# A change to a kernel

A Trainium2 kernel in raw Bass. Each change is traced through the code before it is run; then its result is given, and at the end why.

## The inputs

From the reference program:

~~~python
kernel_name = 'mk_xattn_ffn_d4_seqx_r8_b258b1'
~~~

The reference program's inputs, by name, type and shape:

~~~text
x: float32 [8, 128, 256]
ctx_2048: float32 [8, 128, 256]
L0_ffn_gate_w: float32 [8, 256]
L0_ffn_w13: float32 [8, 512, 256]
L0_ffn_w2: float32 [8, 256, 256]
L0_ffn_sw1: float32 [256, 256]
L0_ffn_sw2: float32 [256, 256]
L0_ffn_sw3: float32 [256, 256]
L0_ffn_expert_bias: float32 [8]
L1_ffn_w1: float32 [1024, 256]
L1_ffn_g1: float32 [256]
L1_ffn_w2: float32 [1024, 256]
L1_ffn_g2: float32 [256]
L1_ffn_w3: float32 [256, 1024]
L1_ffn_g3: float32 [1024]
L2_xattn_ln_w: float32 [256]
L2_xattn_ln_b: float32 [256]
L2_xattn_wq: float32 [2048, 256]
L2_xattn_wq_scale: float32 []
L2_xattn_q_in_scale: float32 [256]
L2_xattn_wqx: float32 [2048, 256]
L2_xattn_wqx_scale: float32 []
L2_xattn_qx_in_scale: float32 [256]
L2_xattn_wk: float32 [1024, 256]
L2_xattn_wk_scale: float32 []
L2_xattn_k_in_scale: float32 [256]
L2_xattn_wv: float32 [1024, 256]
L2_xattn_wv_scale: float32 []
L2_xattn_v_in_scale: float32 [256]
L2_xattn_w_kv_x: float32 [2048, 256]
L2_xattn_qln_w: float32 [128]
L2_xattn_qln_b: float32 [128]
L2_xattn_kln_w: float32 [128]
L2_xattn_kln_b: float32 [128]
L2_xattn_qxln_w: float32 [128]
L2_xattn_qxln_b: float32 [128]
L2_xattn_kxln_w: float32 [128]
L2_xattn_kxln_b: float32 [128]
L2_xattn_wproj: float32 [256, 4096]
L2_xattn_proj_w_scale: float32 []
L2_xattn_proj_in_scale: float32 []
L2_xattn_proj_smooth: float32 [4096]
L2_ffn_positions: int32 [2, 128]
L2_ffn_ln1_w: float32 [256]
L2_ffn_ln2_w: float32 [256]
L2_ffn_q_w: float32 [3072, 256]
L2_ffn_kv_w: float32 [4160, 256]
L2_ffn_o_w: float32 [256, 2048]
L2_ffn_gate_w: float32 [16, 256]
L2_ffn_w1: float32 [16, 352, 256]
L2_ffn_w2: float32 [16, 256, 176]
L2_ffn_sh_gu_w: float32 [704, 256]
L2_ffn_sh_down_w: float32 [256, 352]
L3_xattn_Wq: float32 [256, 2048]
L3_xattn_Wk: float32 [256, 2048]
L3_xattn_Wv: float32 [256, 2048]
L3_xattn_Wo: float32 [2048, 256]
L3_ffn_w_gate: float32 [704, 256]
L3_ffn_w_up: float32 [704, 256]
L3_ffn_w_down: float32 [256, 704]
L3_ffn_up_reorder_index: int32 [256]
L3_ffn_down_reorder_index: int32 [704]
~~~

## The kernel

This version passes the check below. Parts that the changes do not touch are left out, as marked.

~~~python
from contextlib import ExitStack
import numpy as np
import concourse.bass as bass
from concourse import mybir
ALU = mybir.AluOpType
ACT = mybir.ActivationFunctionType
AX = mybir.AxisListType
F32 = mybir.dt.float32
BF16 = mybir.dt.bfloat16
I32 = mybir.dt.int32
U16 = mybir.dt.uint16
P = 128
B = 8
D = 256
KC = D // P
STAGES = range(7)
NH = 16
HD = 128
QUADS = NH // 4
# ... lines 20 to 64 left out
def is_zero(b):
    return isinstance(b, int) and b == 0
# ... lines 67 to 77 left out
    def __init__(self, eng, sem, base=0):
        self.eng, self.sem, self.base, self.n = eng, sem, base, 0
# ... lines 80 to 88 left out
class Pool:
# ... lines 90 to 93 left out
    def sb(self, name, shape, dt=F32):
        return self.stack.enter_context(self.nc.sbuf_tensor(f"{self.prefix}_{name}", shape, dt))
    def ps(self, name, shape, dt=F32):
        return self.stack.enter_context(self.nc.psum_tensor(f"{self.prefix}_{name}", shape, dt))
    def sem(self, name):
        sem = self.stack.enter_context(self.nc.semaphore(f"{self.prefix}_{name}"))
        self.sems.append(sem)
        return sem
# ... lines 102 to 127 left out
def mx_round(nc, order, m, src, dst):
# ... lines 129 to 132 left out
    order.mark(dve.tensor_scalar(m.magic[:, :].bitcast(I32), src.bitcast(I32), EXPONENT, None, ALU.bitwise_and))
    order.step(dve.tensor_reduce(m.amax[:, :], blocks(src), AX.X, ALU.max, apply_absolute_value=True))
# ... lines 135 to 139 left out
    order.step(dve.scalar_tensor_tensor(out=blocks(m.magic[:, :]), in0=blocks(m.magic[:, :]), scalar=GRID,
                                        in1=spread(m.least[:, :]), op0=ALU.mult, op1=ALU.max))
    order.step(dve.tensor_tensor(m.sum[:, :], src, m.magic[:, :], ALU.add))
# ... lines 143 to 145 left out
def normalise_all(nc, G, T, out, eps=1e-5):
# ... lines 147 to 162 left out
    T.stats = T.sb("stats", [P, B, 6])
    T.mv = T.sb("mv", [P, B, 2])
    T.ve = T.sb("ve", [P, B])
    T.rstd = T.sb("rstd", [P, B])
    T.var_ready = T.sem("var_ready")
    T.rstd_ready = T.sem("rstd_ready")
    T.ln_ready = T.sem("ln_ready")
# ... lines 170 to 173 left out
def stage_setup(nc, G, A):
    with ExitStack() as ctx:
        T = Pool(nc, ctx, "setup")
        zeroed = T.sem("zeroed")
        made = T.sem("made")
        with nc.Block() as block:
            @block.sync
            def _(sp):
                sp.dma_start(G.x[:, :, :], A["x"].rearrange("b s d -> s b d")).then_inc(G.loaded, 16)
                sp.dma_start(G.ctx[:, :, :], A["ctx_2048"].rearrange("b s d -> s b d")).then_inc(G.loaded, 16)
                sp.dma_start(G.ctxT[:, :, :, :], A["ctxT"].rearrange("(c p) b s -> p c b s", p=P)).then_inc(G.loaded, 16)
                sp.wait_ge(G.loaded, 48)
# ... lines 186 to 196 left out
def stage_l0_xattn(nc, G, A):
    with ExitStack() as ctx:
        T = Pool(nc, ctx, "l0a")
# ... lines 200 to 212 left out
        order = T.sem("order")
# ... lines 214 to 218 left out
        with nc.Block() as block:
# ... lines 220 to 223 left out
            def _(dve):
# ... lines 225 to 255 left out
                def step(b, u, next_one):
# ... lines 257 to 261 left out
                    if not is_zero(b):
# ... lines 263 to 329 left out
def stage_l0_ffn(nc, G, A):
    with ExitStack() as ctx:
        T = Pool(nc, ctx, "l0f")
# ... lines 333 to 345 left out
        wq = [T.sb(f"wq{u}", [P, 2, D], BF16) for u in range(2)]
# ... lines 347 to 352 left out
        before = T.sb("before", [P, E0, E0])
# ... lines 354 to 371 left out
        loaded, order, prep_order, token_order = T.sem("loaded"), T.sem("order"), T.sem("prep_order"), T.sem("token_order")
# ... lines 373 to 376 left out
        xT_turned, xT_ready = T.sem("xT_turned"), T.sem("xT_ready")
# ... lines 378 to 387 left out
        with nc.Block() as block:
            @block.sync
            def _(sp):
                sp.dma_start(gateT[:, :, :], A["L0_gateT"].rearrange("(c p) e -> p c e", p=P)).then_inc(loaded, 16)
                sp.dma_start(sw1T[:, :, :], A["L0_sw1T"].rearrange("(c p) e -> p c e", p=P)).then_inc(loaded, 16)
                sp.dma_start(sw3T[:, :, :], A["L0_sw3T"].rearrange("(c p) e -> p c e", p=P)).then_inc(loaded, 16)
                sp.dma_start(sw2T[:, :, :], A["L0_sw2T"].rearrange("(c p) e -> p c e", p=P)).then_inc(loaded, 16)
                sp.dma_start(ebias[:, :], A["L0_ffn_expert_bias"].rearrange("(a e) -> a e", a=1).to_broadcast([P, E0]))\
                    .then_inc(loaded, 16)
                w13 = A["L0_ffn_w13"].rearrange("e (t r p) d -> (e t) p r d", p=P, r=2)
                w2 = A["L0_ffn_w2"].rearrange("e (t r p) d -> (e t) p r d", p=P, r=2)
                def rows(source):
                    def body(n, u):
                        wait(sp, wq_ready, n - 1 if source is w13 else n + PAIRS13 - 1)
                        src = source[bass.ds(n, 1)] if not isinstance(n, int) else source[n:n + 1]
                        sp.dma_start(wrow[u][:, :, :], src.rearrange("a p r d -> p (a r) d"))\
# ... lines 404 to 428 left out
            def _(dve):
                T.order = o = Order(dve, order)
                normalise_all(nc, G, T, xf)
                for g in range(2 * KC):
                    dve.wait_ge(xT_turned, g + 1)
                    c, half = divmod(g, 2)
                    nc.vector.tensor_copy(xfT[:, c, half * 512:(half + 1) * 512], psA[g][:, :]).then_inc(xT_ready, 1)
                dve.wait_ge(scores_ready, 1)
                dve.wait_ge(loaded, 80)
# ... lines 438 to 465 left out
                def prep(n, u):
# ... lines 467 to 469 left out
                    mx_round(nc, o, mx, wrow[u][:, :, :].rearrange("p r d -> p (r d)"),
                             wq[u][:, :, :].rearrange("p r d -> p (r d)")).then_inc(wq_ready, 1)
# ... lines 472 to 496 left out
                def step(b, u, next_one):
                    if next_one:
                        quantise_tokens(b + 1, 1 - u)
                    if not is_zero(b):
# ... lines 501 to 544 left out
            def _(pe):
# ... lines 546 to 552 left out
                pe.wait_ge(loaded, 80)
                pe.wait_ge(xT_ready, 2 * KC)
# ... lines 555 to 575 left out
                def prep(n, u):
                    pe.wait_ge(wq_ready, n + 1)
                    wait(pe, wT_ready, n)
                    for r in range(2):
                        for c in range(KC):
                            last = nc.tensor.transpose(psW[:, r, c, :], wq[u][:, r, c * P:(c + 1) * P], G.identb[:, :])
# ... lines 582 to 629 left out
def stage_l1_xattn(nc, G, A):
    with ExitStack() as ctx:
        T = Pool(nc, ctx, "l1a")
        HEADS = 8
        HD = P // HEADS
# ... lines 635 to 650 left out
        order, parity_made, zeroed, vs_made, ks_ready = (
            T.sem("order"), T.sem("parity_made"), T.sem("zeroed"), T.sem("vs_made"), T.sem("ks_ready"))
# ... lines 653 to 656 left out
        scale = HD ** -0.5
# ... lines 658 to 661 left out
        with nc.Block() as block:
            @block.gpsimd
            def _(pool):
# ... lines 665 to 667 left out
                for h in range(HEADS):
                    nc.gpsimd.affine_select(out=pcol[:, h:h + 1].bitcast(F32), in_=G.ones[:, 0:1],
                                            compare_op=ALU.is_ge, fill=0.0, base=-HD * h, pattern=[[0, 1]],
# ... lines 671 to 673 left out
                for h in range(HEADS):
                    nc.gpsimd.affine_select(out=pcol[:, h:h + 1].bitcast(F32), in_=pcol[:, h:h + 1].bitcast(F32),
                                            compare_op=ALU.is_ge, fill=0.0, base=HD * (h + 1) - 1, pattern=[[0, 1]],
# ... lines 677 to 748 left out
            def _(act):
                act.wait_ge(zeroed, 1)
                for s in range(2):
                    heads = lambda t: t.rearrange("p c b (g s k) -> p (c b) g s k", s=2, k=HD)[:, :, :, s, :]
# ... lines 753 to 813 left out
def stage_l1_ffn(nc, G, A, W):
    with ExitStack() as ctx:
        T = Pool(nc, ctx, "l1f")
# ... lines 817 to 862 left out
        order, first_order, second_order, loaded, summed, totals = (
            T.sem("order"), T.sem("first_order"), T.sem("second_order"), T.sem("loaded"), T.sem("summed"), T.sem("totals"))
# ... lines 865 to 875 left out
        with nc.Block() as block:
            @block.sync
            def _(sp):
                for j, (name, chunks) in enumerate((("L1_w1T", KC), ("L1_w2T", KC), ("L1_w3T", HC))):
                    sp.dma_start(w[j][:, :].rearrange("p (c o) -> p c o", c=chunks),
                                 A[name].rearrange("(c p) o -> p c o", p=P)).then_inc(loaded, 16)
                sp.dma_start(g12[:, 0, :], row(A["L1_ffn_g1"], D)).then_inc(loaded, 16)
                sp.dma_start(g12[:, 1, :], row(A["L1_ffn_g2"], D)).then_inc(loaded, 16)
                sp.dma_start(g3[:, :], row(A["L1_ffn_g3"], H1)).then_inc(loaded, 16)
                sp.wait_ge(loaded, 96)
# ... lines 886 to 901 left out
            def _(dve):
                T.order = o = Order(dve, order)
                normalise_all(nc, G, T, xn)
                dve.wait_ge(loaded, 96)
# ... lines 906 to 977 left out
                def step(b, u, next_one):
                    gate(b, u)
                    if not is_zero(b):
# ... lines 981 to 1061 left out
    def __init__(self, T, scale, rep=1, name="", psS=None, psT=None, psO=None):
# ... lines 1063 to 1067 left out
        self.probs = [T.sb(f"{name}probs{u}", [P, 4, P]) for u in range(2)]
        self.pT = T.sb(f"{name}pT", [P, 4, P])
        self.psS = psS or T.ps(f"{name}psS", [P, 4, P])
        self.psT = psT or T.ps(f"{name}psT", [P, 4, P])
        self.psO = psO or T.ps(f"{name}psO", [P, 4, P])
        self.scores_ready, self.max_taken, self.bias_ready, self.probs_ready = (
            T.sem(f"{name}scores_ready"), T.sem(f"{name}max_taken"), T.sem(f"{name}bias_ready"),
            T.sem(f"{name}probs_ready"))
        self.inverted, self.normed, self.turned, self.pT_ready, self.o_ready = (
            T.sem(f"{name}inverted"), T.sem(f"{name}normed"), T.sem(f"{name}turned"), T.sem(f"{name}pT_ready"),
            T.sem(f"{name}o_ready"))
    def maxima(self, nc, dve, n, s):
        dve.wait_ge(self.scores_ready, n + 1)
        nc.vector.tensor_reduce(self.nmax[:, s, :], self.psS[:, :, :], AX.X, ALU.max, negate=True)\
            .then_inc(self.max_taken, 1)
        dve.wait_ge(self.max_taken, n + 1)
        nc.vector.tensor_scalar(self.bias[:, s, :], self.nmax[:, s, :], self.scale, None, ALU.mult)\
            .then_inc(self.bias_ready, 1)
    def normalise(self, nc, dve, n, s):
        dve.wait_ge(self.probs_ready, n + 1)
        nc.vector.reciprocal(self.rtotal[:, s, :], self.total[:, s, :]).then_inc(self.inverted, 1)
        dve.wait_ge(self.inverted, n + 1)
        nc.vector.tensor_tensor(self.probs[s][:, :, :], self.probs[s][:, :, :],
                                self.rtotal[:, s, :].unsqueeze(2).to_broadcast([P, 4, P]), ALU.mult)\
            .then_inc(self.normed, 1)
    def exponentials(self, nc, act, n, s):
        act.wait_ge(self.bias_ready, n + 1)
        wait(act, self.turned, n - 1)
        for j in range(4):
            last = nc.scalar.activation(self.probs[s][:, j, :], self.psS[:, j, :], ACT.Exp,
                                        bias=self.bias[:, s, j:j + 1], scale=self.scale,
                                        accum_out=self.total[:, s, j:j + 1])
        last.then_inc(self.probs_ready, 1)
    def copy_turned(self, nc, act, n):
        act.wait_ge(self.turned, n + 1)
        nc.scalar.copy(self.pT[:, :, :], self.psT[:, :, :]).then_inc(self.pT_ready, 1)
    def scores(self, nc, pe, n, qT, kT, i, mask=None, ident=None):
        wait(pe, self.probs_ready, n)
        if mask is not None:
            nc.tensor.matmul(self.psS[:, :, :], ident, mask, start=True, stop=False)
        for j in range(4):
            h = 4 * i + j
            last = nc.tensor.matmul(self.psS[:, j, :], qT[:, h, :], kT[:, h // self.rep, :],
                                    start=mask is None, stop=mask is None or j == 3)
        last.then_inc(self.scores_ready, 1)
    def turn(self, nc, pe, n, s, ident):
        pe.wait_ge(self.normed, n + 1)
        wait(pe, self.pT_ready, n)
        for j in range(4):
            last = nc.tensor.transpose(self.psT[:, j, :], self.probs[s][:, j, :], ident)
        last.then_inc(self.turned, 1)
    def values(self, nc, pe, n, v, i, o_free, o_count):
        pe.wait_ge(self.pT_ready, n + 1)
        wait(pe, o_free, o_count)
        for j in range(4):
            h = 4 * i + j
            last = nc.tensor.matmul(self.psO[:, j, :], v[:, h // self.rep, :], self.pT[:, j, :],
                                    start=True, stop=True)
        last.then_inc(self.o_ready, 1)
def attention_16(nc, G, A, prefix, weights, scale, causal, residual, rms_w=None, eps=1e-6):
    with ExitStack() as ctx:
        T = Pool(nc, ctx, prefix)
        wq, wk, wv = (T.sb(n, [P, KC, NH * HD]) for n in ("wq", "wk", "wv"))
        wo = T.sb("wo", [P, NH, D])
        tokens = residual
        alloc_norm(T)
        if causal:
            lnw = T.sb("lnw", [P, D])
            square = T.sb("square", [P, D])
            ss, vrms, rrms = T.sb("ss", [P, B]), T.sb("vrms", [P, B]), T.sb("rrms", [P, B])
            mask = T.sb("mask", [P, 4, P], BF16)
        xr = T.sb("xr", [P, D])
        xT = [T.sb(f"xT{u}", [P, KC, P]) for u in range(2)]
        cT = xT if causal else [T.sb(f"cT{u}", [P, KC, P]) for u in range(2)]
        qT = [T.sb(f"qT{u}", [P, NH, P]) for u in range(2)]
        kT = [T.sb(f"kT{u}", [P, NH, P]) for u in range(2)]
        v = [T.sb(f"v{u}", [P, NH, HD]) for u in range(2)]
        oT = T.sb("oT", [P, 2, 4, P])
        at = Attention(T, scale)
        psQ = [T.ps(f"psQ{u}", [P, 4, P]) for u in range(3)]
        psY = T.ps("psY", [P, D])
        psX = T.ps("psX", [P, KC, P])
        ln_loaded, wo_loaded = T.sem("ln_loaded"), T.sem("wo_loaded")
        loaded, order, x_ready, x_turned, xT_ready = (
            T.sem("loaded"), T.sem("order"), T.sem("x_ready"), T.sem("x_turned"), T.sem("xT_ready"))
        q_done, k_done, v_done, q_ready, k_ready, v_ready = (
            T.sem("q_done"), T.sem("k_done"), T.sem("v_done"), T.sem("q_ready"), T.sem("k_ready"), T.sem("v_ready"))
        oT_ready, oT_used, added, mask_made = (
            T.sem("oT_ready"), T.sem("oT_used"), T.sem("added"), T.sem("mask_made"))
        squared, ms_ready, rrms_ready, cT_ready = (
            T.sem("squared"), T.sem("ms_ready"), T.sem("rrms_ready"), T.sem("cT_ready"))
        with nc.Block() as block:
            @block.sync
# ... lines 1161 to 1173 stand in the diff
                rstd_all(nc, G, T)
                if causal:
                    nc.gpsimd.memset(mask[:, :, :], 0.0).then_inc(mask_made, 1)
                    pool.wait_ge(mask_made, 1)
                    nc.gpsimd.affine_select(out=mask[:, :, :], in_=mask[:, :, :], compare_op=ALU.is_ge,
                                            fill=-1e9 / scale, base=0, pattern=[[0, 4], [-1, P]],
                                            channel_multiplier=1).then_inc(mask_made, 1)
                    pool.wait_ge(ms_ready, 1)
                    nc.gpsimd.tensor_tensor(rrms[:, :], vrms[:, :], G.minus_half[:, 0:B], ALU.pow)\
                        .then_inc(rrms_ready, 1)
                else:
                    def body(b, u):
                        wait(pool, v_done, QUADS * (b - 1))
                        nc.gpsimd.tensor_copy(cT[u][:, :, :], G.ctxT[:, :, b, :]).then_inc(cT_ready, 1)
                    per_sequence(pool, body)
            @block.vector
            def _(dve):
                T.order = o = Order(dve, order)
                normalise_all(nc, G, T, tokens if causal else None)
                if causal:
                    dve.wait_ge(ln_loaded, 16)
                    dve.wait_ge(squared, B)
                    nc.vector.tensor_scalar(vrms[:, :], ss[:, :], 1.0 / D, eps, ALU.mult, ALU.add).then_inc(ms_ready, 1)
                    dve.wait_ge(rrms_ready, 1)
                def scale_tokens(b):
                    wait(dve, x_turned, b)
                    if causal:
                        nc.vector.scalar_tensor_tensor(out=xr[:, :], in0=tokens[:, b, :],
                                                       scalar=rrms[:, bass.ds(b, 1)], in1=lnw[:, :],
                                                       op0=ALU.mult, op1=ALU.mult).then_inc(x_ready, 1)
                    else:
                        nc.vector.tensor_scalar(xr[:, :], tokens[:, b, :], column(T.mv, b, 0), column(T.rstd, b),
                                                ALU.subtract, ALU.mult).then_inc(x_ready, 1)
                def copy_tokens(b, u):
                    dve.wait_ge(x_turned, b + 1)
                    wait(dve, v_done, QUADS * (b - 1))
                    nc.vector.tensor_copy(xT[u][:, :, :], psX[:, :, :]).then_inc(xT_ready, 1)
                def prepare(b, u):
                    scale_tokens(b)
                    copy_tokens(b, u)
                def project(b, u, i):
                    dve.wait_ge(v_done, QUADS * b + i + 1)
                    nc.vector.tensor_copy(v[u][:, 4 * i:4 * i + 4, :], psQ[2][:, :, :]).then_inc(v_ready, 1)
                def copy_values(b, u, i):
                    n = QUADS * b + i
                    dve.wait_ge(at.o_ready, n + 1)
                    wait(dve, oT_used, n - 1)
                    nc.vector.tensor_copy(oT[:, i % 2, :, :], at.psO[:, :, :]).then_inc(oT_ready, 1)
                def add(b):
                    dve.wait_ge(oT_used, QUADS * (b + 1))
                    nc.vector.tensor_tensor(residual[:, b, :], residual[:, b, :], psY[:, :], ALU.add)\
                        .then_inc(added, 1)
                def quad(b, u, i, pieces, more, inputs):
                    at.maxima(nc, dve, QUADS * b + i, i % 2)
                    if i == 1 and not is_zero(b):
                        add(b - 1)
                    if not (is_zero(b) and i == 0):
                        copy_values(*quad_before(b, u, i, QUADS))
                    if i == 2 and inputs:
                        scale_tokens(b + 2)
                    at.normalise(nc, dve, QUADS * b + i, i % 2)
                    if i == 2 and inputs:
                        copy_tokens(b + 2, u)
                    for piece in pieces:
                        project(*piece)
                def finish():
                    copy_values(B - 1, 1, QUADS - 1)
                    add(B - 1)
                pipeline(dve, QUADS, 1, prepare, project, quad, lambda: None, finish)
            @block.scalar
            def _(act):
                if causal:
                    act.wait_ge(T.ln_ready, 1)
                    for b in range(B):
                        nc.scalar.activation(square[:, :], tokens[:, b, :], ACT.Square, accum_out=ss[:, b:b + 1])\
                            .then_inc(squared, 1)
                        act.wait_ge(squared, b + 1)
                def project(b, u, i):
                    n = QUADS * b + i
                    act.wait_ge(q_done, n + 1)
                    wait(act, at.scores_ready, QUADS * (b - 1))
                    nc.scalar.copy(qT[u][:, 4 * i:4 * i + 4, :], psQ[0][:, :, :]).then_inc(q_ready, 1)
                    act.wait_ge(k_done, n + 1)
                    nc.scalar.copy(kT[u][:, 4 * i:4 * i + 4, :], psQ[1][:, :, :]).then_inc(k_ready, 1)
                def quad(b, u, i, pieces, more, inputs):
                    at.exponentials(nc, act, QUADS * b + i, i % 2)
                    for piece in pieces:
                        project(*piece)
                    at.copy_turned(nc, act, QUADS * b + i)
# ... lines 1263 to 1269 stand in the diff
                    pe.wait_ge(x_ready, b + 1)
                    wait(pe, xT_ready, b)
                    for c in range(KC):
                        last = nc.tensor.transpose(psX[:, c, :], xr[:, c * P:(c + 1) * P], G.ident[:, :])
# ... lines 1274 to 1279 stand in the diff
                            pe.wait_ge(cT_ready, b + 1)
                    for bank, w, rhs, done, free in ((0, wq, xT, q_done, q_ready), (1, wk, cT, k_done, k_ready)):
                        wait(pe, free, n)
                        for j in range(4):
                            h = 4 * i + j
                            for c in range(KC):
                                last = nc.tensor.matmul(psQ[bank][:, j, :], w[:, c, h * HD:(h + 1) * HD],
                                                        rhs[u][:, c, :], start=(c == 0), stop=(c == KC - 1))
                        last.then_inc(done, 1)
                    wait(pe, v_ready, n)
                    for c in range(KC):
                        last = nc.tensor.matmul(psQ[2][:, :, :], cT[u][:, c, :], wv[:, c, 4 * i * HD:4 * (i + 1) * HD],
                                                start=(c == 0), stop=(c == KC - 1))
                    last.then_inc(v_done, 1)
                def scores(b, u, i):
                    pe.wait_ge(q_ready, QUADS * b + i + 1)
                    pe.wait_ge(k_ready, QUADS * b + i + 1)
                    at.scores(nc, pe, QUADS * b + i, qT[u], kT[u], i, mask[:, :, :] if causal else None,
                              G.identb[:, :])
                def values(b, u, i):
                    pe.wait_ge(v_ready, QUADS * b + i + 1)
                    at.values(nc, pe, QUADS * b + i, v[u], i, oT_ready, QUADS * b + i)
                def output(b, u, i):
                    n = QUADS * b + i
                    pe.wait_ge(oT_ready, n + 1)
                    if is_zero(b) and i == 0:
                        pe.wait_ge(wo_loaded, 16)
                    if i == 0:
                        wait(pe, added, b)
                    for j in range(4):
                        last = nc.tensor.matmul(psY[:, :], oT[:, i % 2, j, :], wo[:, 4 * i + j, :],
                                                start=(i == 0 and j == 0), stop=(i == QUADS - 1 and j == 3))
                    last.then_inc(oT_used, 1)
                def quad(b, u, i, pieces, more, inputs):
                    before = None if is_zero(b) and i == 0 else quad_before(b, u, i, QUADS)
                    if before:
                        values(*before)
                    for piece in pieces:
                        project(*piece)
                    if before:
                        output(*before)
                    if i == 2 and inputs:
                        prepare(b + 2, u)
                    at.turn(nc, pe, QUADS * b + i, i % 2, G.ident[:, :])
                    if more:
                        scores(*quad_behind(b, u, i, QUADS))
                def finish():
                    values(B - 1, 1, QUADS - 1)
                    output(B - 1, 1, QUADS - 1)
                pipeline(pe, QUADS, 1, prepare, project, quad, lambda: scores(0, 0, 0), finish)
NG = 8
S1, S2 = NH * HD, NG * HD
class CondWeights:
    PIECE = 2048
    CASTS = [("wk", "L2x_wkT", 0, 2), ("wv", "L2x_wvT", 0, 2), ("wq", "L2x_wqT", 0, 1), ("wq", "L2x_wqT", 1, 2),
             ("wqx", "L2x_wqxT", 0, 1), ("wqx", "L2x_wqxT", 1, 2)] + \
            [("wproj", "L2x_wprojT", 8 * k, 8 * k + 8) for k in range(4)]
    def __init__(self, nc, ctx):
        T = Pool(nc, ctx, "cw")
        self.wq, self.wqx = T.sb("wq", [P, KC, S1], BF16), T.sb("wqx", [P, KC, S1], BF16)
        self.wk, self.wv = T.sb("wk", [P, KC, S2], BF16), T.sb("wv", [P, KC, S2], BF16)
        self.wproj = T.sb("wproj", [P, 2 * NH, D], BF16)
        self.wkv = T.sb("wkv", [P, KC, 2 * S2])
        self.stage = [T.sb(f"stage{u}", [P, self.PIECE]) for u in range(2)]
        self.lnw, self.lnb = T.sb("lnw", [P, D]), T.sb("lnb", [P, D])
        self.in_row = T.sb("in_row", [P, 4, D])
        self.scales = T.sb("scales", [P, 40])
        self.inverse = T.sb("inverse", [P, 40])
        self.wscale = T.sb("wscale", [P, 8])
        self.wsq = T.sb("wsq", [P, 4])
        self.head_w, self.head_b = T.sb("head_w", [P, 4]), T.sb("head_b", [P, 4])
        self.head_ws, self.head_bs = T.sb("head_ws", [P, 4]), T.sb("head_bs", [P, 4])
        self.out_scale = T.sb("out_scale", [P, 1])
        self.rows = nc.dram_tensor("cw_rows", [40, P], F32).ap()
        self.small_loaded, self.inverted, self.rows_stored, self.rows_loaded = (
            T.sem("small_loaded"), T.sem("inverted"), T.sem("rows_stored"), T.sem("rows_loaded"))
        self.staged = [T.sem(f"staged{u}") for u in range(2)]
        self.cast, self.consts_made, self.wkv_loaded = T.sem("cast"), T.sem("consts_made"), T.sem("wkv_loaded")
        self.SMALL = 16 * (8 + 1 + 2 + 8 + 2)
    def load_small(self, sp, A):
# ... lines 1360 to 1391 left out
    def constants(self, nc, pool):
# ... lines 1393 to 1401 left out
        for j in (0, 2):
            inc(nc.gpsimd.tensor_scalar(self.head_ws[:, j:j + 1], self.head_ws[:, j:j + 1], HD ** -0.5, None, ALU.mult))
            inc(nc.gpsimd.tensor_scalar(self.head_bs[:, j:j + 1], self.head_bs[:, j:j + 1], HD ** -0.5, None, ALU.mult))
    CONSTS = 10
    def cast_piece(self, nc, pool, n):
        name, source, lo, hi = self.CASTS[n]
        dst = {"wk": self.wk, "wv": self.wv, "wq": self.wq, "wqx": self.wqx, "wproj": self.wproj}[name]
# ... lines 1409 to 1411 left out
def stage_l2_xattn(nc, G, A, W):
    with ExitStack() as ctx:
        T = Pool(nc, ctx, "l2x")
        NQ = 2 * QUADS
# ... lines 1416 to 1431 left out
        kn, qn = T.sb("kn", [P, 2, 4, HD]), T.sb("qn", [P, 2, 4, HD])
        qT = T.sb("qT", [P, 4, 4, P])
        kT = T.sb("kT", [P, 2, 4, P])
        vraw = T.sb("vraw", [P, 2, 4, HD])
        vsm = T.sb("vsm", [P, 3, 8, HD])
# ... lines 1437 to 1447 left out
        smooth_loaded, order, pool_order = T.sem("smooth_loaded"), T.sem("order"), T.sem("pool_order")
        x_var, x_rstd, xn_ready, scaled_ready, xq_ready, x_turned = (
            T.sem("x_var"), T.sem("x_rstd"), T.sem("xn_ready"), T.sem("scaled_ready"), T.sem("xq_ready"), T.sem("x_turned"))
# ... lines 1451 to 1461 left out
        cross = lambda t: t % NQ >= QUADS
# ... lines 1463 to 1468 left out
        with nc.Block() as block:
# ... lines 1470 to 1474 left out
            def _(pool):
# ... lines 1476 to 1519 left out
                def scale_values(t):
                    j = t // 2
                    at_ = 1024 * (j % QUADS)
                    pool.wait_ge(v_copied, j + 1)
                    wait(pool, o_ready, 2 * j - 4)
                    for g in range(2):
                        nc.gpsimd.tensor_tensor(
                            vsm[:, j % 3, 4 * g:4 * g + 4, :].rearrange("p (g r) d -> p g r d", r=2),
                            vraw[:, j % 2, 2 * g:2 * g + 2, :].unsqueeze(2).to_broadcast([P, 2, 2, HD]),
                            smooth_row[:, at_ + 512 * g:at_ + 512 * g + 512].rearrange("p (g r d) -> p g r d", r=2, d=HD),
# ... lines 1530 to 1560 left out
            def _(dve):
# ... lines 1562 to 1582 left out
                def round_inputs(b):
                    wait(dve, x_turned, b)
                    nc.vector.tensor_tensor(xq[:, :, :], raised[:, :, :], magic[:, :, :], ALU.subtract)\
                        .then_inc(xq_ready, 1)
                def apply_scales(b):
                    dve.wait_ge(x_turned, b + 1)
# ... lines 1589 to 1775 left out
            def _(pe):
                def turn_inputs(b):
# ... lines 1778 to 1785 left out
                    last.then_inc(x_turned, 1)
# ... lines 1787 to 1807 left out
                def product(out, pairs):
                    for j, (values, weights) in enumerate(pairs):
                        last = nc.tensor.matmul(out[:, :, :], values, weights, start=(j == 0), stop=(j == len(pairs) - 1))
                    return last
                def keys_or_values(t):
# ... lines 1813 to 1817 left out
                    if cross(t):
                        if t == QUADS:
                            pe.wait_ge(W.wkv_loaded, 16)
                        pairs = terms(t, None, W.wkv, col + S2 * (i % 2))
                    else:
                        pairs = terms(t, 3 if i % 2 else 1, W.wv if i % 2 else W.wk, col)
                    product(bank(2 * t), pairs).then_inc(kv_done, 1)
                def queries(t):
# ... lines 1826 to 1828 left out
                    pairs = terms(t, 2 if cross(t) else 0, W.wqx if cross(t) else W.wq, 512 * (i % QUADS))
# ... lines 1830 to 1893 left out
def stage_l2_ffn(nc, G, A):
    with ExitStack() as ctx:
        T = Pool(nc, ctx, "l2f")
# ... lines 1897 to 1899 left out
        qw = A["L2f_qT"].rearrange("(c p) (h r) -> p c h r", p=P, h=NH)[:, :, :, 0:HD]
        kv = heads(A["L2f_kvT"])
        weights = [qw, kv[:, :, 0:NH * HD], kv[:, :, NH * HD:2 * NH * HD], heads(A["L2f_oT"])]
        attention_16(nc, G, A, "l2fa", weights, (HD + ROPE) ** -0.5, True, hid, row(A["L2_ffn_ln1_w"], D))
        moe_16(nc, G, A, hid)
def moe_16(nc, G, A, hid):
    with ExitStack() as ctx:
        T = Pool(nc, ctx, "moe")
# ... lines 1908 to 1922 left out
        before = T.sb("before", [P, E2, E2])
# ... lines 1924 to 1939 left out
        small_loaded, loaded, order, squared, ms_ready, rrms_ready, x2_ready, before_made = (
            T.sem("small_loaded"), T.sem("loaded"), T.sem("order"), T.sem("squared"), T.sem("ms_ready"), T.sem("rrms_ready"),
            T.sem("x2_ready"), T.sem("before_made"))
        x_turned, x2T_ready, logits_ready, shifted_ready, exp_ready, x2s_ready = (
            T.sem("x_turned"), T.sem("x2T_ready"), T.sem("logits_ready"), T.sem("shifted_ready"),
# ... lines 1945 to 1953 left out
        def groups_behind(b, u, e):
            if e == 0 and not is_zero(b):
# ... lines 1956 to 1961 left out
        with nc.Block() as block:
            @block.sync
            def _(sp):
                sp.dma_start(lnw[:, :], row(A["L2_ffn_ln2_w"], D)).then_inc(small_loaded, 16)
                sp.dma_start(gate[:, :, :], A["L2f_gateT"].rearrange("(c p) e -> p c e", p=P)).then_inc(small_loaded, 16)
                for c in range(KC):
                    sp.dma_start(w1[:, c, 0:E2, :], A["L2f_w1T"][c * P:(c + 1) * P, :, :]).then_inc(loaded, 16)
                    for j in range(NE - E2):
                        sp.dma_start(w1[:, c, E2 + j, :].rearrange("p (s i) -> p s i", s=2),
                                     A["L2f_shT"][c * P:(c + 1) * P, :].rearrange("p (s j i) -> p j s i", s=2, i=I2)
                                     [:, j, :, :]).then_inc(loaded, 16)
# ... lines 1973 to 1996 left out
            def _(dve):
# ... lines 1998 to 2005 left out
                for g in range(2 * KC):
                    c, half = divmod(g, 2)
                    dve.wait_ge(x_turned, g + 1)
# ... lines 2009 to 2038 left out
                def body(b, u):
                    for e in range(NE):
# ... lines 2041 to 2047 left out
                        for args in groups_behind(b, u, e):
                            group(*args)
                            if args[2] == 0 and not is_zero(b):
# ... lines 2051 to 2077 left out
            def _(pe):
                for g in range(2 * KC):
# ... lines 2080 to 2085 left out
                    last.then_inc(x_turned, 1)
# ... lines 2087 to 2093 left out
                pe.wait_ge(loaded, LOADED)
                def group(b, u, g):
# ... lines 2096 to 2104 left out
                    elif not is_zero(b):
                        down(b - 1, 1 - u, GROUPS - 1)
                def down(b, u, g):
                    s = (u * GROUPS + g) % 2
                    pe.wait_ge(actT_ready, GROUPS * b + g + 1)
                    if is_zero(b) and g == 0:
# ... lines 2111 to 2133 left out
def stage_l3_xattn(nc, G, A):
    weights = [A[n].rearrange("(c p) o -> p c o", p=P) for n in ("L3_xattn_Wq", "L3_xattn_Wk", "L3_xattn_Wv", "L3_xattn_Wo")]
    attention_16(nc, G, A, "l3a", weights, HD ** -0.5, False, G.x)
# ... lines 2137 to 2142 left out
def stage_l3_ffn(nc, G, A):
    with ExitStack() as ctx:
        T = Pool(nc, ctx, "l3f")
# ... lines 2146 to 2194 left out
        loaded, order, first_order, second_order, numbered, hot_ready, hot_used = (
            T.sem("loaded"), T.sem("order"), T.sem("first_order"), T.sem("second_order"), T.sem("numbered"),
# ... lines 2197 to 2200 left out
        xq_ready, x_turned, xqT_ready, gu_ready, g_ready, silu_ready = (
            T.sem("xq_ready"), T.sem("x_turned"), T.sem("xqT_ready"), T.sem("gu_ready"), T.sem("g_ready"),
# ... lines 2203 to 2207 left out
        with nc.Block() as block:
            @block.sync
            def _(sp):
                up_idx, dn_idx = A["L3_ffn_up_reorder_index"], A["L3_ffn_down_reorder_index"]
                sp.dma_start(up_col_i[:, :], up_idx.rearrange("(p t) -> p t", p=P)).then_inc(loaded, 16)
                sp.dma_start(dn_row_i[:, :], row(dn_idx, I3)).then_inc(loaded, 16)
                sp.dma_start(dn_col_i[:, :], dn_idx.rearrange("(p t) -> p t", t=DT)).then_inc(loaded, 16)
# ... lines 2215 to 2226 left out
            def _(dve):
# ... lines 2228 to 2230 left out
                dve.wait_ge(loaded, 48)
                for out, src in ((number, number_i), (pnumber, pnumber_i), (dn_row, dn_row_i), (up_col, up_col_i),
                                 (dn_col, dn_col_i)):
                    o.mark(nc.vector.tensor_copy(out[:, :], src[:, :]))
# ... lines 2235 to 2253 left out
                for m in range(3):
# ... lines 2255 to 2258 left out
                    parts = [(slice(0, P), slice(0, IC - 1)), (slice(0, TAIL), slice(IC - 1, IC))] if m < 2 \
                        else [(slice(0, P), slice(0, KC))]
# ... lines 2261 to 2303 left out
                def first(b, u):
# ... lines 2305 to 2314 left out
                    wait(dve, x_turned, b - 1)
# ... lines 2316 to 2352 left out
            def _(act):
# ... lines 2354 to 2363 left out
                def first(b, u):
                    act.wait_ge(x_turned, b + 1)
# ... lines 2366 to 2379 left out
            def _(pe):
# ... lines 2381 to 2425 left out
                def first(b, u):
# ... lines 2427 to 2430 left out
                    last.then_inc(x_turned, 1)
# ... lines 2432 to 2464 left out
        T = Pool(nc, ctx, "store")
# ... lines 2466 to 2473 left out
def build(nc, A, out):
    with ExitStack() as ctx:
# ... lines 2476 to 2483 left out
        G.loaded = G.sem("loaded")
# ... lines 2485 to 2533 left out
def kernel(**inputs):
# ... lines 2535 to 2538 left out
    for name, (source, axes) in _LAYOUTS.items():
# ... lines 2540 to 2548 left out
        A[name] = nc.dram_tensor(f"in_{name}", a.shape, mybir.dt.from_np(a.dtype), kind="ExternalInput").ap()
# ... lines 2550 to 2553 left out
~~~

## The check

Each version is built for the chip and then run in the instruction-level simulator with its race detector on. The run must end, and the outputs must be finite and agree with the reference within bounds. A version can fail by a data race, a semaphore race, a deadlock, NaN or inf, wrong values, a read of memory that it has not written, or a refusal by the build. The simulator fills memory that was never written with NaN and refuses most reads of bytes that still belong to an earlier tile.

## Change 1, to the kernel above

~~~diff
--- before.py
+++ after.py
@@ -1161,13 +1161,15 @@
             def _(sp):
                 if causal:
                     sp.dma_start(lnw[:, :], rms_w).then_inc(ln_loaded, 16)
-                for t, src in zip((wq, wk, wv), weights):
-                    if len(src.shape) == 4:
-                        for c in range(KC):
-                            sp.dma_start(t[:, c, :].rearrange("p (h r) -> p h r", h=NH), src[:, c, :, :])\
-                                .then_inc(loaded, 16)
-                    else:
-                        sp.dma_start(t[:, :, :], src).then_inc(loaded, 16)
+                for i in range(QUADS):
+                    cols = slice(4 * i * HD, 4 * (i + 1) * HD)
+                    for t, src in zip((wq, wk, wv), weights):
+                        if len(src.shape) == 4:
+                            for c in range(KC):
+                                sp.dma_start(t[:, c, cols].rearrange("p (h r) -> p h r", h=4),
+                                             src[:, c, 4 * i:4 * (i + 1), :]).then_inc(loaded, 16)
+                        else:
+                            sp.dma_start(t[:, :, cols], src[:, :, cols]).then_inc(loaded, 16)
                 sp.dma_start(wo[:, :, :], weights[3]).then_inc(wo_loaded, 16)
             @block.gpsimd
             def _(pool):
@@ -1263,7 +1265,6 @@
                 pipeline(act, QUADS, 1, lambda b, u: None, project, quad, lambda: None, lambda: None)
             @block.tensor
             def _(pe):
-                pe.wait_ge(loaded, 64 if causal else 48)
                 if causal:
                     pe.wait_ge(mask_made, 2)
                 def prepare(b, u):
@@ -1274,6 +1275,8 @@
                     last.then_inc(x_turned, 1)
                 def project(b, u, i):
                     n = QUADS * b + i
+                    if is_zero(b):
+                        pe.wait_ge(loaded, (64 if causal else 48) * (i + 1))
                     if i == 0:
                         pe.wait_ge(xT_ready, b + 1)
                         if not causal:
~~~

### Trace

1. The hunks, in order.
   - Hunk 1 (sync queue): the loads of `wq`, `wk`, `wv` are cut into four groups of 512 columns, `cols = slice(4 * i * HD, 4 * (i + 1) * HD)`. Every piece still increments `loaded` by 16. `wo` follows on `wo_loaded`.
   - Hunk 2 (tensor queue): `pe.wait_ge(loaded, 64 if causal else 48)` is removed from the head of the block.
   - Hunk 3 (tensor queue): `project` gains `pe.wait_ge(loaded, (64 if causal else 48) * (i + 1))` when `is_zero(b)`.
   - No tile, PSUM bank or semaphore is added.

2. Do the new pieces cover the same bytes? `NH = 16`, `HD = 128`, so each weight has 2048 columns in a row of `[P, KC, NH * HD]`. The groups are columns 0:512, 512:1024, 1024:1536 and 1536:2048. In the four-axis branch the destination `t[:, c, cols]` is `[128, 512]`, rearranged with `h=4` to `[128, 4, 128]`. The source `src[:, c, 4 * i:4 * (i + 1), :]` is `[128, 4, 128]` as well, because `qw` is cut to `0:HD`. In the other branch both sides are `[128, 2, 512]`. Shapes agree and the last axis is contiguous, so the coverage is exact.

3. Do the counts match? In the causal call, `qw` has the axes `p c h r`, so it takes the four-axis branch with two DMAs per group. The body of `heads` is left out, but `kv[:, :, 0:NH * HD]` cuts a third axis by 2048 columns. The old threshold of 64 is four DMAs: two for `wq`, one each for `wk` and `wv`. Per group that is again 4 × 16 = 64, and 256 in total. In the non-causal call the `weights` are `p c o`, so a group is three DMAs, 48, and the total is 192. The largest waits are 64 × 4 = 256 and 48 × 4 = 192, both reachable. No wait is stuck on arithmetic.

4. Do the columns of group i cover what `project(0, u, i)` reads? For Q and K, `h = 4 * i + j`, so `w[:, c, h * HD:(h + 1) * HD]` stays inside columns 512·i to 512·i + 511. For V the read is `wv[:, c, 4 * i * HD:4 * (i + 1) * HD]`, the same range. The intended pairing is right: group 0 is meant for i = 0 and so on. For b = 1 and later there is no wait on `loaded`; these depend on the b = 0 projections having come first on the tensor queue. The body of `pipeline` is left out, so that order is not proved here.

5. Does the removed wait guard anything before the first `project`? `prepare` on the tensor queue reads `xr` and `G.ident` and is guarded by `x_ready`; it touches no weight. `output` reads `wo` after `wo_loaded`, on its own semaphore with one DMA. Nothing else in the printed tensor code reads `wq`, `wk` or `wv`. This part closes.

6. Does `loaded >= 64` mean that group 0 has landed? The sync queue runs the `for i in range(QUADS)` loop with no wait inside. So in the causal call all 16 DMAs may be in flight together, and in the other call all 12. All increment the one semaphore `loaded`.

7. Trace of i = 0 in the causal call. The wait is `loaded >= 64`. DMAs 0 to 3 are group 0 and DMAs 4 to 7 are group 1. The Trainium skill's DMA page states that each DMA's 16 is made of +1 steps from SDMA engines that finish independently, that completion is not FIFO per issuing engine, and that two in-flight DMAs sharing one semaphore can satisfy a wait for the earlier one too soon. Suppose DMAs 0, 1 and 2 have posted 48, while DMA 3, which carries `wv[:, :, 0:512]`, has posted 10. DMA 4 may already have posted 6. The count is 64 and the wait passes with part of `wv` not written. So the wait can be met by different increments.

8. The middle trip, i = 1: the wait is 128, with groups 2 and 3 (DMAs 8 to 15) still able to add. The same ambiguity holds. At i = 2 the wait is 192 and group 3 can supply part of it. At i = 3 the wait is 256, which is the total, so only the completion of all 16 DMAs can meet it; that one is sound. In the non-causal call the waits 48, 96 and 144 are ambiguous and 192 is sound.

9. Is there another line that orders the groups? Between groups the sync engine runs no `wait_ge(loaded, ...)`, and one queue does not stand in for one: the same page says that placing DMAs on the same queue is not a substitute for the completion semaphore. The tensor engine's other waits in `project` are `xT_ready`, `cT_ready`, `free` and `v_ready`, and none depends on the weight DMAs. Nothing closes the suspicion.

10. How did the code before differ? Its single wait was at 64 or 48, the total of all increments made on `loaded`. `ln_loaded` and `wo_loaded` were kept apart, so no other in-flight DMA could feed the count. The change keeps one semaphore and turns three of its four waits into partial counts.

11. How does the fault show first? The bytes at risk are weight columns, read by matmuls while their DMA may still be writing. That would also be an unordered access to the same memory, and in a slow schedule stale or never written data. The root is the wait itself: `loaded` at 64 can be reached by increments from group 0 or group 1. That property follows from the program and does not require the simulated DMAs to finish out of order. A data race on `wq`, `wk` or `wv` is its consequence.

12. Weighing. Shapes, column ranges and the final totals hold. The partial waits on one semaphore shared by 12 or 16 concurrent DMAs do not. The first such wait in program order is i = 0 in the causal call from `stage_l2_ffn`, provided that stage runs before `stage_l3_xattn`; the other call has the same fault. The forecast is a semaphore race on `loaded`, with a data race on the weights as the less likely label.

Verdict before the run: it fails with a semaphore race (chance of passing: 6 in 100).

### Result

The version failed with a semaphore race.

~~~text
SemaphoreRace: PE (I-13842) waits for semaphore $110 l2fa_loaded >= 64, which can be met by SP (I-12967) (incremented it to 16), SP (I-12968) (incremented it to 32), SP (I-12969) (incremented it to 48), SP (I-12970) (incremented it to 64) and also by SP (I-12979) (incremented it to 208), SP (I-12980) (incremented it to 224), SP (I-12981) (incremented it to 240), SP (I-12982) (incremented it to 256): on hardware the wait may pass after either.
~~~

## Trying a fix

Step 7 found this fault: PE's wait for `l2fa_loaded >= 64` means group 0, I-12967 to I-12970, but I-12979 to I-12982 of group 3, counted to 208 through 256, can feed it too. Each group needs its own semaphore, waited at that group's full total.

~~~diff
--- before.py
+++ after.py
@@ -1149,6 +1149,7 @@
         psX = T.ps("psX", [P, KC, P])
         ln_loaded, wo_loaded = T.sem("ln_loaded"), T.sem("wo_loaded")
-        loaded, order, x_ready, x_turned, xT_ready = (
-            T.sem("loaded"), T.sem("order"), T.sem("x_ready"), T.sem("x_turned"), T.sem("xT_ready"))
+        loaded = [T.sem(f"loaded{i}") for i in range(QUADS)]
+        order, x_ready, x_turned, xT_ready = (
+            T.sem("order"), T.sem("x_ready"), T.sem("x_turned"), T.sem("xT_ready"))
         q_done, k_done, v_done, q_ready, k_ready, v_ready = (
             T.sem("q_done"), T.sem("k_done"), T.sem("v_done"), T.sem("q_ready"), T.sem("k_ready"), T.sem("v_ready"))
@@ -1168,7 +1169,7 @@
                             for c in range(KC):
                                 sp.dma_start(t[:, c, cols].rearrange("p (h r) -> p h r", h=4),
-                                             src[:, c, 4 * i:4 * (i + 1), :]).then_inc(loaded, 16)
+                                             src[:, c, 4 * i:4 * (i + 1), :]).then_inc(loaded[i], 16)
                         else:
-                            sp.dma_start(t[:, :, cols], src[:, :, cols]).then_inc(loaded, 16)
+                            sp.dma_start(t[:, :, cols], src[:, :, cols]).then_inc(loaded[i], 16)
                 sp.dma_start(wo[:, :, :], weights[3]).then_inc(wo_loaded, 16)
             @block.gpsimd
@@ -1277,5 +1278,5 @@
                     n = QUADS * b + i
                     if is_zero(b):
-                        pe.wait_ge(loaded, (64 if causal else 48) * (i + 1))
+                        pe.wait_ge(loaded[i], 64 if causal else 48)
                     if i == 0:
                         pe.wait_ge(xT_ready, b + 1)
~~~

Each `loaded[i]` receives only group i's four DMAs (64) or three (48), so the wait at that total can be met only when all of them have landed. Both calls of `attention_16` share the mend. The risk is three more semaphores per call against the 256 on the core, of which some are reserved, likely affordable with `$110` in the message, and the left-out `pipeline`, which must likely run every b = 0 projection before the later ones. Chance of passing: 92 in 100.

The patched version passed the check.

The run confirms that four semaphores, each waited for at its group's total, leave no race, and that three more per call fit. It was not run on a chip. The patch cures the fault: later groups cannot feed `loaded[i]`. It keeps the column groups and their separate waits and gives up three semaphores per call. A semaphore for each group is one cure, not the only one as the try's "needs" has it: on one semaphore, a wait on the sync queue for each group's running total, before the next group's DMAs are issued, would order the later increments after the counted ones. The forecast's "likely" on `pipeline` was a guess at left-out lines; the pass bears it out in the simulator.

## Why change 1 failed

A wait for a count identifies its DMAs only if every increment it does not count is ordered after the wait, or after the increments that it counts. Issue order supplies neither: the Trainium skill's DMA page says that completion is not FIFO per issuing engine. A chip would be exposed too: matmuls could read weight columns that have not landed (not run). The earlier kernel was protected by waiting once for the total.

The trace in hindsight. The forecast was right. Steps 6 and 7 decided it: no wait in the loop, one semaphore, and a wait at a partial count.

Step 7 illustrates with group 1, while the message names group 3; step 6 had already allowed all 16 DMAs.

Step 3 rested on the left-out body of `heads`; the message's last count of 256, which is 4 × 64, and the patched version, which passes with a wait of 64 on each group's own semaphore, bear it out. Step 4 left the order inside `pipeline` open; the patched version still waits only when `is_zero(b)` and passes, which settles it for the simulator only. The prefix `l2fa` shows that the reported wait is in the causal call, as step 12 expected; the stage order itself is not printed. The data race that step 11 names as a consequence is not in the message.

To carry over. When one wait on a DMA semaphore's total is split into waits on partial counts, check whether any increment that a wait does not count is ordered neither after that wait nor after the increments that it counts. If there is one, the partial count does not identify a group, whatever the issue order.
